# A change to a kernel

A Trainium2 kernel in Tile for eight cores. Each change is traced through the code before it is run; then its result is given, and at the end why.

## The inputs

From the reference program:

~~~python
kernel_name = 'mk_adaln_d1_jaxref_r8_a389e4'
~~~

The reference program's inputs, by name, type and shape, before any split over the cores:

~~~text
L0_attn_x: bfloat16 [16, 512, 128]
L0_attn_wq: bfloat16 [128, 128]
L0_attn_bq: bfloat16 [128]
L0_attn_wk: bfloat16 [128, 128]
L0_attn_bk: bfloat16 [128]
L0_attn_wv: bfloat16 [128, 128]
L0_attn_bv: bfloat16 [128]
L0_attn_wo: bfloat16 [128, 128]
L0_attn_bo: bfloat16 [128]
L0_ffn_gate_w: bfloat16 [8, 128]
L0_ffn_w1: bfloat16 [8, 128, 128]
L0_ffn_w2: bfloat16 [8, 128, 128]
L0_ffn_w3: bfloat16 [8, 128, 128]
L0_ffn_w1s: bfloat16 [1, 128, 128]
L0_ffn_w2s: bfloat16 [1, 128, 128]
L0_ffn_w3s: bfloat16 [1, 128, 128]
L0_c: bfloat16 [16, 128]
L0_wmod: bfloat16 [128, 768]
~~~

## The kernel

This version passes the check below.

~~~python
from contextlib import ExitStack
from concourse import bass_isa, mybir
import concourse.bass as bass
import concourse.tile as tile
from concourse.libnrt import ArmIdentity
from concourse.replica_groups import get_dma_mask_from_physical
F32 = mybir.dt.float32
BF16 = mybir.dt.bfloat16
ACTF = mybir.ActivationFunctionType
ALU = mybir.AluOpType
AX = mybir.AxisListType
ET = mybir.EngineType
PSUM = bass.MemoryType.PSUM
NB = 2
S = 512
D = 128
H = 16
NW = 8
PAD = 32
NE = 8
BIG = -1.0e30
L_HI, L_LO = 1.0e28, 1.0e-30
SHIFT = 40.0
EPS = 1e-5
SCALE = 8 ** -0.5
NC = 8
ARMS = 256
def _chip(k):
    a = ArmIdentity(k, n=ARMS)
    return [m for m in range(ARMS) if m // 128 == k // 128 and ArmIdentity(m, n=ARMS).pa.rid == a.pa.rid]
_ROUTES = {}
def _route(k, rank):
    if (k, rank) not in _ROUTES:
        src = ArmIdentity(k, n=ARMS).pa
        to = next(a.pa for a in (ArmIdentity(m, n=ARMS) for m in _chip(k)) if a.logical % NC == rank)
        _ROUTES[k, rank] = to, (get_dma_mask_from_physical(src.phys, to.phys) if src.phys != to.phys else 0)
    return _ROUTES[k, rank]
def input_shard_spec():
    c8 = ("core_a", "core_b", "hbm")
    return {"L0_attn_x": (c8, None, None), "L0_c": (c8, None)}
def kernel(tc, ins, outs):
    with ExitStack() as ctx:
        _body(ctx, tc, tc.nc, ins, outs[0])
def _body(ctx, tc, nc, ins, out):
    ent = ctx.enter_context
    cst = ent(tc.tile_pool(name="cst", bufs=1))
    wk = ent(tc.tile_pool(name="wk", bufs=2))
    sp = ent(tc.tile_pool(name="sp", bufs=2, space=PSUM))
    mp = ent(tc.tile_pool(name="mp", bufs=2, space=PSUM))
    pp = ent(tc.tile_pool(name="pp", bufs=2, space=PSUM))
    V, A, T, G = nc.vector, nc.scalar, nc.tensor, nc.gpsimd
    def ct(name, shape, dt=BF16):
        return cst.tile(shape, dt, name=name)
    x = ins["L0_attn_x"]
    xl0 = ct("xl0", [128, 4, D])
    xt = [ct(f"xt{b}", [128, 4, D]) for b in range(NB)]
    cc_ = ct("cc", [128, 2])
    cols = ct("cols", [128, 4])
    gwT = ct("gwT", [128, 8])
    wmod = ct("wmod", [128, 768])
    wsq = ct("wsq", [128, 4, 128])
    w1 = ct("w1", [128, NE + 1, 128])
    w2 = ct("w2", [128, NE + 1, 128])
    w3 = ct("w3", [128, NE + 1, 128])
    ident = ct("ident", [128, 128])
    sel = ct("sel", [128, 64])
    amask = ct("amask", [128, 3, 128])
    bmask = ct("bmask", [128, 8, 64])
    hmask = ct("hmask", [128, 8], F32)
    hmaskw = ct("hmaskw", [128, 8, 64])
    ones1 = ct("ones1", [1, 128])
    onesq = ct("onesq", [128, 128])
    zer = ct("zer", [128, 512])
    epst = ct("epst", [128, 1], F32)
    colf = ct("colf", [128, 4], F32)
    mod = ct("mod", [128, 6, 2], F32)
    gsc = ct("gsc", [128, 2, 2], F32)
    wT = ct("wT", [128, 4, 128])
    sc = ct("sc", [128, 2], F32)
    schi = ct("schi", [128, 2])
    sclo = ct("sclo", [128, 2])
    woG = [ct(f"woG{b}", [128, 128]) for b in range(NB)]
    w2G = [ct(f"w2G{b}", [128, NE + 1, 128]) for b in range(NB)]
    gbr = ct("gbr", [128, 2, 128])
    brow = [ct(f"brow{b}", [1, 128]) for b in range(NB)]
    hT = [ct(f"hT{b}", [128, S + 2 * PAD]) for b in range(NB)]
    kT = [ct(f"kT{b}", [128, S + 2 * PAD]) for b in range(NB)]
    q = [ct(f"q{b}", [128, S]) for b in range(NB)]
    qx = [ct(f"qx{b}", [128, NW, 8, 64]) for b in range(NB)]
    vt = [ct(f"vt{b}", [128, NW, 8, 18]) for b in range(NB)]
    onz = [ct(f"onz{i}", [128, 2, 8, 16]) for i in range(2)]
    rla = ct("rla", [128, NB, NW, 8], F32)
    oT = [ct(f"oT{b}", [128, S]) for b in range(NB)]
    y = [ct(f"y{b}", [128, 4, 128], F32) for b in range(NB)]
    h2T = [ct(f"h2T{b}", [128, 4, 128]) for b in range(NB)]
    gg = [ct(f"gg{b}", [128, 4, 2, 128]) for b in range(NB)]
    gT = [ct(f"gT{b}", [128, 2, 512]) for b in range(NB)]
    gbs = [ct(f"gbs{b}", [128, NE + 1, 512]) for b in range(NB)]
    xg = [ct(f"xg{b}", [128, NE + 1, 512]) for b in range(NB)]
    ob = [ct(f"ob{b}", [128, 4, 128]) for b in range(NB)]
    xh = {k: ct(f"xh{k}", [128, 4, 128]) for k in ("a0", "a1", "m0", "m1")}
    st = {k: ct(f"st{k}", [128, 4, 6], F32) for k in xh}
    mv = {k: ct(f"mv{k}", [128, 4, 2], F32) for k in xh}
    rs = {k: ct(f"rs{k}", [128, 4], F32) for k in xh}
    nm = {k: ct(f"nm{k}", [128, 4], F32) for k in xh}
    def dma(o, i):
        nc.sync.dma_start(out=o, in_=i)
    def loads():
        xa = x[0].rearrange("(j p) d -> p j d", p=128)
        dma(xl0[:, 0:2], xa[:, 0:2])
        dma(cc_[:], ins["L0_c"].rearrange("b d -> d b"))
        dma(wmod[:, 0:256], ins["L0_wmod"][:, 0:256])
        dma(xl0[:, 2:4], xa[:, 2:4])
        dma(wsq[:, 0, :], ins["L0_attn_wq"][:, :])
        dma(wsq[:, 1, :], ins["L0_attn_wk"][:, :])
        dma(cols[:, 0:1], ins["L0_attn_bq"].rearrange("(d o) -> d o", o=1))
        dma(cols[:, 1:2], ins["L0_attn_bk"].rearrange("(d o) -> d o", o=1))
        dma(wsq[:, 2, :], ins["L0_attn_wv"][:, :])
        dma(xt[1][:], x[1].rearrange("(p j) d -> p j d", j=4))
        dma(wmod[:, 256:768], ins["L0_wmod"][:, 256:768])
        dma(wsq[:, 3, :], ins["L0_attn_wo"][:, :])
        dma(cols[:, 2:3], ins["L0_attn_bv"].rearrange("(d o) -> d o", o=1))
        dma(cols[:, 3:4], ins["L0_attn_bo"].rearrange("(d o) -> d o", o=1))
        dma(xt[0][:], x[0].rearrange("(p j) d -> p j d", j=4))
        dma(gwT[:], ins["L0_ffn_gate_w"].rearrange("e d -> d e"))
        for t, n in ((w1, "w1"), (w3, "w3"), (w2, "w2")):
            dma(t[:, 0, :], ins["L0_ffn_" + n + "s"][0])
            dma(t[:, 1:9, :], ins["L0_ffn_" + n].rearrange("e d h -> d e h"))
    def consts1():
        V.memset(zer[:], 0.0)
        V.memset(epst[:], EPS)
        G.memset(ident[:], 0.0)
        G.affine_select(out=ident[:], in_=ident[:], pattern=[[-1, 128]], compare_op=ALU.not_equal,
                        fill=1.0, base=0, channel_multiplier=1)
        V.memset(ones1[:], 1.0)
        V.memset(onesq[:], 1.0)
        V.memset(amask[:, 1, :], SHIFT / SCALE / -BIG)
        V.tensor_tensor(sel[:], ident[:, 0:64], ident[:, 64:128], ALU.add)
        V.tensor_scalar(bmask[:], sel[:].unsqueeze(1).to_broadcast([128, 8, 64]), BIG, None, ALU.mult)
        for hb in (0, 64):
            am = amask[hb:hb + 64, 1, :]
            G.affine_select(out=am, in_=am, pattern=[[1, 128]], compare_op=ALU.is_ge,
                            fill=1.0, base=0, channel_multiplier=-1)
            G.affine_select(out=am, in_=am, pattern=[[-1, 128]], compare_op=ALU.is_ge,
                            fill=1.0, base=64, channel_multiplier=1)
        for t in (hT[0], kT[0]):
            G.memset(t[:, 0:PAD], 0.0)
            G.memset(t[:, PAD + S:], 0.0)
        G.tensor_copy(amask[:, 0, :], amask[:, 1, :])
        G.memset(amask[:, 0, 0:32], 1.0)
        G.tensor_copy(amask[:, 2, :], amask[:, 1, :])
        G.memset(amask[:, 2, 96:128], 1.0)
        for b in range(NB):
            G.memset(vt[b][:, :, :, 16:17], 1.0)
            V.memset(gg[b][:], 0.0)
        for t in onz:
            G.memset(t[:], 0.0)
        for t in (hT[1], kT[1]):
            G.memset(t[:, 0:PAD], 0.0)
            G.memset(t[:, PAD + S:], 0.0)
    def consts2():
        V.tensor_reduce(hmask[:], sel[:].rearrange("p (j d) -> p j d", d=8), AX.X, ALU.add)
        V.tensor_copy(hmaskw[:], hmask[:].unsqueeze(2).to_broadcast([128, 8, 64]))
    def bn(k, src, js):
        for j in js:
            V.bn_stats(st[k][:, j, :], src[:, j, :])
    def aggr(k, js):
        for j in js:
            V.bn_aggr(mv[k][:, j, :], st[k][:, j, :])
    def rstd(k, js):
        sl = slice(js[0], js[-1] + 1)
        A.activation(rs[k][:, sl], mv[k][:, sl, 1], ACTF.Ln, bias=epst[:])
        A.activation(rs[k][:, sl], rs[k][:, sl], ACTF.Exp, scale=-0.5)
    nwt = {}
    def newton(k):
        if k not in nwt:
            nwt[k] = [ct(f"{n}{k}", [128, 4], F32) for n in ("nu", "num", "ny", "nt")]
        u, um, yy, t = nwt[k]
        I32 = mybir.dt.int32
        out = [
            lambda: V.tensor_scalar(u[:], mv[k][:, :, 1], EPS, None, ALU.add),
            lambda: V.tensor_scalar(um[:], u[:], -0.5, None, ALU.mult),
            lambda: V.tensor_scalar(t[:].bitcast(I32), u[:].bitcast(I32), 1, None, ALU.logical_shift_right),
            lambda: V.tensor_scalar(yy[:].bitcast(I32), t[:].bitcast(I32), -1, 0x5f3759df, ALU.mult, ALU.add),
        ]
        for i in range(3):
            dst = rs[k] if i == 2 else yy
            out += [
                lambda: V.tensor_tensor(t[:], yy[:], yy[:], ALU.mult),
                lambda: V.tensor_tensor(t[:], t[:], um[:], ALU.mult),
                lambda dst=dst: V.scalar_tensor_tensor(dst[:], t[:], 1.5, yy[:], ALU.add, ALU.mult),
            ]
        return out
    def norm_v(k, src, js):
        for j in js:
            V.tensor_scalar(xh[k][:, j, :], src[:, j, :], mv[k][:, j, 0:1], rs[k][:, j:j + 1],
                            ALU.subtract, ALU.mult)
    def norm_g(k, src, js):
        sl = slice(js[0], js[-1] + 1)
        G.tensor_tensor(nm[k][:, sl], mv[k][:, sl, 0], rs[k][:, sl], ALU.mult)
        G.tensor_scalar(nm[k][:, sl], nm[k][:, sl], -1.0, None, ALU.mult)
        for j in js:
            G.tensor_scalar(xh[k][:, j, :], src[:, j, :], rs[k][:, j:j + 1], nm[k][:, j:j + 1],
                            ALU.mult, ALU.add)
    def xposes(k, js):
        ps = mp.tile([128, 4, 128], BF16, name="xhT", tag="m")
        for j in js:
            T.transpose(ps[:, j, :], xh[k][:, j, :], ident[:])
        return ps
    def silu_c1():
        A.activation(sc[:], cc_[:], ACTF.Exp, scale=-1.0)
        V.tensor_scalar(sc[:], sc[:], 1.0, None, ALU.add)
    def silu_c2():
        V.reciprocal(sc[:], sc[:])
    def silu_c3():
        V.tensor_tensor(schi[:], sc[:], cc_[:], ALU.mult)
    def silu_c4():
        V.tensor_tensor(sc[:], sc[:], cc_[:], ALU.mult)
    def silu_c5():
        V.tensor_tensor(sclo[:], sc[:], schi[:], ALU.subtract)
    mod2 = []
    fil = []
    def fill(n):
        if not fil:
            fil.append(pp.tile([128, 512], F32, name="fil", tag="po"))
        for _ in range(n):
            T.matmul(fil[0][:], lhsT=zer[:, 0:128], rhs=zer[:], start=True, stop=True)
    def mod_mm(blks, parts, pool, tag):
        ps = pool.tile([128, 6, 2], F32, name="mod_ps", tag=tag)
        for blk in blks:
            for k, s in enumerate(parts):
                T.matmul(ps[:, blk, :], lhsT=wmod[:, blk * 128:(blk + 1) * 128], rhs=s[:],
                         start=k == 0, stop=k == len(parts) - 1)
        return ps
    def qkv_half(h):
        cs = slice(PAD + 256 * h, PAD + 256 * h + 256)
        pq = mp.tile([128, 256], F32, name="pqh", tag="m")
        pk = mp.tile([128, 256], F32, name="pkh", tag="m")
        T.matmul(pk[:], lhsT=wT[:, 1, :], rhs=hT[0][:, cs], start=True, stop=True)
        T.matmul(pq[:], lhsT=wT[:, 0, :], rhs=hT[0][:, cs], start=True, stop=True)
        V.tensor_scalar(kT[0][:, cs], pk[:], colf[:, 1:2], None, ALU.add)
        A.activation(q[0][:, 256 * h:256 * h + 256], pq[:], ACTF.Identity, bias=colf[:, 0:1])
    def v_mm(b, w0, w1_):
        pv = mp.tile([128, 4, 8, 16], F32, name="pvp", tag="m")
        for w in range(w0, w1_):
            T.matmul(pv[:, w - w0], lhsT=hT[b][:, 64 * w:64 * w + 128], rhs=wT[:, 2, :], start=True, stop=True)
        return pv
    def qx_w(b, w, eng=V):
        eng.tensor_tensor(qx[b][:, w], q[b][:, 64 * w:64 * w + 64].unsqueeze(1).to_broadcast([128, 8, 64]),
                          hmaskw[:], ALU.mult)
    ptile, po_t = {}, {}
    def qk(g):
        b, w = divmod(g, NW)
        s = sp.tile([128, 2, 512], F32, name="s", tag="s")
        var = 0 if w == 0 else (2 if w == NW - 1 else 1)
        for gr in range(2):
            r = slice(64 * gr, 64 * gr + 64)
            T.matmul(s[:, gr, :], lhsT=kT[b][r, 64 * w:64 * w + 128], rhs=qx[b][r, w], start=True, stop=False)
        for gr in range(2):
            r = slice(64 * gr, 64 * gr + 64)
            T.matmul(s[:, gr, :], lhsT=amask[r, var, :], rhs=bmask[r], start=False, stop=True)
        return s
    def qk_exp(g):
        s = qk(g)
        p = wk.tile([128, 1024], BF16, name="p", tag="p", bufs=4)
        A.activation(p[:], s[:], ACTF.Exp, scale=SCALE)
        ptile[g] = p
    def slow_window(g):
        s = qk(g)
        sb = wk.tile([128, 1024], F32, name="slow_s", tag="slow_s", bufs=1)
        mx = wk.tile([128, 1024], F32, name="slow_m", tag="slow_m", bufs=1)
        V.tensor_copy(sb[:], s[:].rearrange("p g n -> p (g n)"))
        G.partition_all_reduce(mx[:], sb[:], 128, bass_isa.ReduceOp.max)
        V.tensor_tensor(sb[:], sb[:], mx[:], ALU.subtract)
        p = wk.tile([128, 1024], BF16, name="p", tag="p", bufs=4)
        A.activation(p[:], sb[:], ACTF.Exp, scale=SCALE)
        ptile[g] = p
    def pv(g):
        b, w = divmod(g, NW)
        if w % 2 == 0:
            po_t[g // 2] = pp.tile([128, 2, 8, 17], F32, name="po", tag="po")
        po = po_t[g // 2]
        for i in range(8):
            T.matmul(po[:, w % 2, i, :], lhsT=ptile[g][:, 128 * i:128 * i + 128], rhs=vt[b][:, w, i, 0:17],
                     start=True, stop=True)
    def onorm(pr):
        b, w2_ = divmod(pr, 4)
        po = po_t[pr]
        r_ = rla[:, b, 2 * w2_:2 * w2_ + 2, :]
        V.reciprocal(r_, po[:, :, :, 16])
        on = onz[pr % 2]
        for hh in range(2):
            r = slice(64 * hh, 64 * hh + 64)
            V.tensor_tensor(on[r, :, :, 8 * hh:8 * hh + 8], po[r, :, :, 8 * hh:8 * hh + 8],
                            r_[r].unsqueeze(3).to_broadcast([64, 2, 8, 8]), ALU.mult)
    def otr(pr):
        b, w2_ = divmod(pr, 4)
        pt = mp.tile([128, 2, 64], F32, name="pt", tag="m")
        for wi in range(2):
            T.matmul(pt[:, wi, :], lhsT=onz[pr % 2][:, wi], rhs=sel[:], start=True, stop=True)
        V.tensor_copy(oT[b][:, 128 * w2_:128 * w2_ + 128], pt[:])
    wog = ct("wog", [128, 2, 128])
    dg = ct("dg", [128, 2, 128])
    bg = ct("bg", [128, 2])
    ga_ = ct("gabs", [128, 2, 2], F32)
    def gates0():
        V.tensor_copy(mod[:, 2:6, :], mod2[0][:, 2:6, :])
        V.tensor_copy(colf[:, 2:4], cols[:, 2:4])
        G.tensor_scalar(mod[:, 4, :], mod[:, 4, :], 1.0, None, ALU.add)
        gv = mod[:].rearrange("p (a k) b -> p a k b", k=3)[:, :, 2, :]
        G.tensor_scalar(gsc[:], gv, 0.0, 2.0, ALU.is_ge, ALU.mult)
        G.tensor_scalar(gsc[:], gsc[:], -1.0, None, ALU.add)
        G.tensor_tensor(ga_[:], gv, gsc[:], ALU.mult)
        G.tensor_scalar(ga_[:], ga_[:], 0.25, None, ALU.max)
        G.tensor_tensor(gsc[:], gsc[:], ga_[:], ALU.mult)
        for b in range(NB):
            G.tensor_scalar(wog[:, b, :], wsq[:, 3, :], gsc[:, 0, b:b + 1], 0.0, ALU.mult, ALU.add)
        G.tensor_tensor(bg[:], gsc[:, 0, :], colf[:, 3:4].to_broadcast([128, 2]), ALU.mult)
    def gates_dg():
        for b in range(NB):
            G.tensor_scalar(dg[:, b, :], ident[:], gsc[:, 1, b:b + 1], 0.0, ALU.mult, ALU.add)
    def gates1():
        wps = mp.tile([128, 2, 128], BF16, name="wps", tag="m")
        for b in range(NB):
            T.transpose(wps[:, b, :], wog[:, b, :], ident[:])
        for b in range(NB):
            V.tensor_copy(woG[b][:], wps[:, b, :])
    def gates2():
        bps = mp.tile([1, 2, 128], F32, name="bps", tag="m")
        for b in range(NB):
            T.matmul(bps[:, b, :], lhsT=cols[:, 2:3], rhs=woG[b][:], start=True, stop=False)
            T.matmul(bps[:, b, :], lhsT=bg[:, b:b + 1], rhs=ident[:], start=False, stop=True)
        for b in range(NB):
            V.tensor_copy(brow[b][:], bps[:, b, :])
    def gates3():
        gps = mp.tile([128, 2, 128], F32, name="gps", tag="m")
        T.matmul(gps[:], lhsT=onesq[:], rhs=dg[:], start=True, stop=True)
        V.tensor_copy(gbr[:], gps[:])
    def w2g(b):
        G.tensor_tensor(w2G[b][:], w2[:], gbr[:, b, :].unsqueeze(1).to_broadcast([128, NE + 1, 128]), ALU.mult)
    def attn_out(b):
        py = mp.tile([128, 4, 128], F32, name="py", tag="m")
        oTv = oT[b][:].rearrange("d (p j) -> d j p", j=4)
        T.matmul(py[:], lhsT=ones1[:], rhs=brow[b][:].unsqueeze(1).to_broadcast([1, 4, 128]), start=True, stop=False,
                 skip_group_check=True)
        for j in range(4):
            T.matmul(py[:, j, :], lhsT=oTv[:, j, :], rhs=woG[b][:], start=False, stop=True, skip_group_check=True)
        V.tensor_tensor(y[b][:], py[:], xt[b][:], ALU.add)
    def h2(b, ps):
        A.activation(h2T[b][:], ps[:], ACTF.Identity, bias=mod[:, 3, b:b + 1], scale=mod[:, 4, b:b + 1])
    rt = {}
    for b in range(NB):
        rt[b] = [ct(f"{n}{b}", [128, 4, 8], F32) for n in ("lgs", "m8", "e", "se", "tanh")] + [ct(f"ss{b}", [128, 4], F32)]
    def route1(b):
        lg = mp.tile([128, 4, 8], F32, name="lg", tag="m")
        for j in range(4):
            T.matmul(lg[:, j, :], lhsT=h2T[b][:, j, :], rhs=gwT[:], start=True, stop=True)
        lgs, m8, e, se, t, ss = rt[b]
        V.tensor_copy(lgs[:], lg[:])
        for j in range(4):
            V.max(m8[:, j, :], lgs[:, j, :])
        V.tensor_tensor(e[:], lgs[:], m8[:, :, 0:1].to_broadcast([128, 4, 8]), ALU.subtract)
    def route2(b, tanh):
        lgs, m8, e, se, t, ss = rt[b]
        if not tanh:
            A.activation(e[:], e[:], ACTF.Exp)
        else:
            A.activation(t[:], e[:], ACTF.Tanh, scale=-0.5)
            V.tensor_scalar(e[:], t[:], -1.0, 1.0, ALU.mult, ALU.add)
            V.tensor_scalar(t[:], t[:], 1.0, None, ALU.add)
            V.reciprocal(t[:], t[:])
            V.tensor_tensor(e[:], e[:], t[:], ALU.mult)
        V.tensor_tensor(se[:], lgs[:], m8[:, :, 1:2].to_broadcast([128, 4, 8]), ALU.is_ge)
        V.tensor_reduce(ss[:], e[:], AX.X, ALU.add)
        V.tensor_tensor(se[:], se[:], e[:], ALU.mult)
        V.reciprocal(ss[:], ss[:])
        V.tensor_tensor(gg[b][:].rearrange("p j h (i c) -> p j h i c", c=32)[:, :, :, :, 0],
                        se[:].rearrange("p j (h i) -> p j h i", h=2),
                        ss[:].unsqueeze(2).unsqueeze(3).to_broadcast([128, 4, 2, 4]), ALU.mult)
    def gate_rows(b):
        gp = mp.tile([128, 2, 4, 128], BF16, name="gp", tag="m")
        for h in range(2):
            for j in range(4):
                T.transpose(gp[:, h, j, :], gg[b][:, j, h, :], ident[:])
        V.tensor_copy(gT[b][:], gp[:].rearrange("p h j d -> p h (j d)"))
    def gate_bc(b, e):
        h, i = divmod(e - 1, 4)
        G.partition_broadcast(gbs[b][:, e, :], gT[b][32 * i:32 * i + 1, h, :])
    def xg_sb(b, e):
        V.tensor_tensor(xg[b][:, e], h2T[b][:].rearrange("p j d -> p (j d)"), gbs[b][:, e], ALU.mult)
    def mk_xg(b, e):
        gb = mp.tile([128, 4, 128], BF16, name="gb", tag="m")
        for j in range(4):
            T.transpose(gb[:, j, :], gg[b][:, j, (e - 1) // 4, 32 * ((e - 1) % 4):32 * ((e - 1) % 4) + 1].to_broadcast([128, 128]), ident[:])
        V.tensor_tensor(xg[b][:, e].rearrange("p (j d) -> p j d", j=4), h2T[b][:], gb[:], ALU.mult)
    aps, sls, a3s = {}, {}, {}
    def up(u, evac):
        b, e = divmod(u, NE + 1)
        a = sp.tile([128, 2, 512], F32, name="a", tag="s")
        rhs = h2T[b][:].rearrange("p j d -> p (j d)") if e == 0 else xg[b][:, e]
        T.matmul(a[:, 0, :], lhsT=w1[:, e, :], rhs=rhs, start=True, stop=True)
        T.matmul(a[:, 1, :], lhsT=w3[:, e, :], rhs=rhs, start=True, stop=True)
        sl = wk.tile([128, 512], BF16, name="sl", tag="sl", bufs=3)
        A.activation(sl[:], a[:, 0, :], ACTF.Silu)
        a3 = a[:, 1, :]
        if evac:
            a3t = wk.tile([128, 512], BF16, name="a3", tag="a3", bufs=3)
            A.copy(a3t[:], a3)
            a3 = a3t[:]
        sls[u], a3s[u] = sl, a3
    acc = {}
    prs = {}
    def prod(u):
        if u not in prs:
            prs[u] = wk.tile([128, 512], BF16, name="pr", tag="pr", bufs=4)
        V.tensor_tensor(prs[u][:], a3s[u], sls[u][:], ALU.mult)
    def down(u):
        b, e = divmod(u, NE + 1)
        pr = prs[u]
        if e == 0 and b not in acc:
            acc[b] = pp.tile([128, 4, 128], F32, name="acc", tag="po")
        for j in range(4):
            T.matmul(acc[b][:, j, :], lhsT=pr[:, 128 * j:128 * j + 128], rhs=w2G[b][:, e, :],
                     start=(e == 0 and j == 0), stop=(e == NE), skip_group_check=True)
    def fin(b):
        V.tensor_tensor(ob[b][:], acc[b][:], y[b][:], ALU.add)
    every = [ct(f"every{b}", [128, NC, 512]) for b in range(NB)]
    ov = out.rearrange("(r b) (p j) d -> b p r (j d)", b=2, j=4)
    def send(cc, b):
        for arm in tc.SwitchCoreId([ET.Pool], n=ARMS):
            rank = arm.logical % NC
            if rank:
                to, mask = _route(int(arm), 0)
                cc.remote_dma(every[b][:, rank, :], ob[b][:].rearrange("p j d -> p (j d)"),
                              remote_sem=cc.sems[b], pid=to.pnc, routing_id=to.rid, dma_engine_mask=mask)
            else:
                if b == 0:
                    cc.wait_entry_barrier(synchronizes=[every[0][:], every[1][:]])
                total = sum(_route(k, 0)[1].bit_count() for k in _chip(int(arm)) if k != int(arm))
                cc.wait_inc(cc.sems[b], total, acquire=[every[b][:, 1:, :]])
        nc.sync.dma_start(out=ov[b][:, 0:1, :], in_=ob[b][:].rearrange("p (o j) d -> p o (j d)", o=1))
        nc.sync.dma_start(out=ov[b][:, 1:, :], in_=every[b][:, 1:, :])
    with tc.manual_schedule(engines={ET.PE, ET.Activation, ET.DVE, ET.Pool, ET.SP}):
        A.preload_act_table_set("natural_log_exp_and_others")
        loads()
        consts1()
        AJ, BJ = (0, 1), (2, 3)
        bn("a0", xl0, AJ)
        silu_c1()
        aggr("a0", AJ)
        silu_c2()
        rstd("a0", AJ)
        silu_c3()
        norm_v("a0", xl0, AJ)
        bn("a0", xl0, BJ)
        aggr("a0", BJ)
        fill(8)
        ps = mod_mm((0, 1), (schi,), mp, "m")
        V.tensor_scalar(mod[:, 1, :], ps[:, 1, :], 1.0, None, ALU.add)
        V.tensor_copy(mod[:, 0, :], ps[:, 0, :])
        xA = xposes("a0", AJ)
        wps = sp.tile([128, 4, 128], BF16, name="wT_ps", tag="s")
        for i in range(2):
            T.transpose(wps[:, i, :], wsq[:, i, :], ident[:])
        fill(4)
        rstd("a0", BJ)
        A.activation(hT[0][:, PAD:PAD + 256], xA[:, 0:2, :], ACTF.Identity, bias=mod[:, 0, 0:1], scale=mod[:, 1, 0:1])
        V.tensor_copy(wT[:, 0:2, :], wps[:, 0:2, :])
        V.tensor_copy(colf[:, 0:2], cols[:, 0:2])
        norm_v("a0", xl0, BJ)
        consts2()
        qkv_half(0)
        xB = xposes("a0", BJ)
        T.transpose(wps[:, 2, :], wsq[:, 2, :], ident[:])
        silu_c4()
        qx_w(0, 0)
        silu_c5()
        for j in range(4):
            V.bn_stats(st["a1"][:, j, :], xt[1][:, j, :])
        mod2.append(mod_mm((2, 3, 4, 5), (schi, sclo), pp, "po"))
        fill(4)
        A.activation(hT[0][:, PAD + 256:PAD + 512], xB[:, 2:4, :], ACTF.Identity, bias=mod[:, 0, 0:1], scale=mod[:, 1, 0:1])
        qk_exp(0)
        qx_w(0, 1)
        V.tensor_copy(wT[:, 2, :], wps[:, 2, :])
        gates0()
        aggr("a1", (0, 1, 2, 3))
        qkv_half(1)
        pva = v_mm(0, 0, 3)
        qk_exp(1)
        V.tensor_copy(vt[0][:, 0:3, :, 0:16], pva[:, 0:3])
        for w in range(4, 8):
            qx_w(0, w, G)
        gates_dg()
        for b in range(NB):
            G.memset(every[b][:].bitcast(F32), 0.0)
        qx_w(0, 3)
        pvb = v_mm(0, 3, 7)
        V.tensor_copy(vt[0][:, 3:7, :, 0:16], pvb[:])
        pvc = v_mm(0, 7, 8)
        V.tensor_copy(vt[0][:, 7, :, 0:16], pvc[:, 0])
        J4 = (0, 1, 2, 3)
        xs = {}
        def b1_hT():
            A.activation(hT[1][:, PAD:PAD + S].rearrange("d (p j) -> d j p", j=4), xs["a1"][:], ACTF.Identity,
                         bias=mod[:, 0, 1:2], scale=mod[:, 1, 1:2])
        def b1_q():
            pq = mp.tile([128, 512], F32, name="pq", tag="m")
            T.matmul(pq[:], lhsT=wT[:, 0, :], rhs=hT[1][:, PAD:PAD + S], start=True, stop=True)
            A.activation(q[1][:], pq[:], ACTF.Identity, bias=colf[:, 0:1])
        def b1_k():
            pk = mp.tile([128, 512], F32, name="pk", tag="m")
            T.matmul(pk[:], lhsT=wT[:, 1, :], rhs=hT[1][:, PAD:PAD + S], start=True, stop=True)
            V.tensor_scalar(kT[1][:, PAD:PAD + S], pk[:], colf[:, 1:2], None, ALU.add)
        def b1_v(i):
            pvx = v_mm(1, 4 * i, 4 * i + 4)
            A.copy(vt[1][:, 4 * i:4 * i + 4, :, 0:16], pvx[:])
        def xp(k):
            xs[k] = xposes(k, J4)
        def qx1():
            for w in range(2, 8):
                qx_w(1, w, G)
            qx_w(1, 0)
            qx_w(1, 1)
        def lnstat(k, src):
            bn(k, src, J4)
            aggr(k, J4)
        viol = ct("viol", [128, 4], F32)
        violb = ct("violb", [128, 1])
        flag = ct("flag", [1, 1], mybir.dt.int32)
        def guard_flag():
            V.tensor_reduce(viol[:, 0:1], rla[:], AX.XYZ, ALU.max)
            V.tensor_reduce(viol[:, 1:2], rla[:], AX.XYZ, ALU.min)
            V.tensor_scalar(viol[:, 2:3], viol[:, 0:1], L_HI, None, ALU.is_gt)
            V.scalar_tensor_tensor(violb[:], viol[:, 1:2], L_LO, viol[:, 2:3], ALU.is_lt, ALU.add)
            fp = mp.tile([1, 1], F32, name="fp", tag="m")
            T.matmul(fp[:], lhsT=violb[:], rhs=onesq[:, 0:1], start=True, stop=True)
            V.tensor_copy(flag[:], fp[:])
        mid = {
            0: [lambda: qx_w(0, 2)],
            6: [lambda: rstd("m0", J4), lambda: norm_v("m0", y[0], J4)],
            7: [lambda: h2(0, xs["m0"])],
        }
        extra = {
            0: [lambda: rstd("a1", J4), lambda: norm_v("a1", xt[1], J4)],
            1: [lambda: xp("a1"), b1_hT, gates1],
            2: [b1_q, b1_k, qx1, gates2],
            3: [lambda: b1_v(0), lambda: b1_v(1), gates3, lambda: w2g(0), lambda: w2g(1)],
            5: [lambda: attn_out(0), lambda: lnstat("m0", y[0])],
            6: [lambda: xp("m0")],
            7: [lambda: route1(0), lambda: route2(0, False)],
        }
        for i in range(9):
            if 0 < i < 8:
                qk_exp(2 * i)
            for f in mid.get(i, []):
                f()
            if i >= 2:
                otr(i - 2)
            if 0 < i < 8:
                qk_exp(2 * i + 1)
            if i >= 1:
                pv(2 * i - 2)
                pv(2 * i - 1)
                onorm(i - 1)
            for f in extra.get(i, []):
                f()
        cc = ctx.enter_context(tc.collective(replica_groups=[list(range(NC))],
                                             shared_outs=[every[0][:], every[1][:]], sems=2))
        NU = 2 * (NE + 1)
        EV = lambda u: u < 9 or u % 3 == 1
        def early_experts():
            up(0, EV(0))
            mk_xg(0, 1)
            prod(0)
            up(1, EV(1))
            mk_xg(0, 2)
        guard_flag()
        early_experts()
        otr(7)
        gate_rows(0)
        attn_out(1)
        prod(1)
        down(0)
        for e in range(3, 9):
            gate_bc(0, e)
        bad = nc.values_load(flag[0:1, 0:1], engines=[ET.PE, ET.Activation, ET.DVE, ET.Pool], min_val=0, max_val=512)
        with tc.If(bad > 0, preferred_fallthrough_block=False):
            for g in range(16):
                slow_window(g)
                pv(g)
                if g % 2:
                    onorm(g // 2)
                    otr(g // 2)
            attn_out(0)
            attn_out(1)
            lnstat("m0", y[0])
            for f in newton("m0"):
                f()
            norm_v("m0", y[0], J4)
            xp("m0")
            h2(0, xs["m0"])
            route1(0)
            route2(0, True)
            early_experts()
            gate_rows(0)
            prod(1)
            down(0)
            for e in range(3, 9):
                gate_bc(0, e)
        nt = newton("m1")
        lnstat("m1", y[1])
        work = {
            1: nt[0:7],
            2: nt[7:] + [lambda: norm_v("m1", y[1], J4)],
            3: [lambda: xp("m1")],
            4: [lambda: h2(1, xs["m1"]), lambda: route1(1)],
            5: [lambda: route2(1, True), lambda: gate_rows(1)] + [lambda e=e: gate_bc(1, e) for e in range(3, 9)],
        }
        xg_sb(0, 3)
        for u in range(1, NU + 1):
            if u + 1 < NU:
                up(u + 1, EV(u + 1))
            if u < NU:
                n = u + 3
                if n < NU and n % 9 != 0:
                    (mk_xg if n % 9 < 3 else xg_sb)(*divmod(n, 9))
                if u > 1:
                    prod(u)
            for f in work.get(u, []):
                f()
            if u > 1:
                down(u - 1)
            if u - 1 == 8:
                fin(0)
                send(cc, 0)
        fin(1)
        send(cc, 1)
~~~

## The check

Each version is built for the chip and then run in the instruction-level simulator with its race detector on. The run must end, and the outputs must be finite and agree with the reference within bounds. A version can fail by a data race, a semaphore race, a deadlock, NaN or inf, wrong values, a read of memory that it has not written, or a refusal by the build. The simulator fills memory that was never written with NaN and refuses most reads of bytes that still belong to an earlier tile. Tile gives a tile its slot at its first write; tiles of one tag take their slots in the order in which the code first writes them, while other ready work may be reordered; a deadlock over slots is found when the kernel is built.

## Change 1, to the kernel above

~~~diff
--- before.py
+++ after.py
@@ -46,8 +46,8 @@
     cst = ent(tc.tile_pool(name="cst", bufs=1))
     wk = ent(tc.tile_pool(name="wk", bufs=2))
     sp = ent(tc.tile_pool(name="sp", bufs=2, space=PSUM))
-    mp = ent(tc.tile_pool(name="mp", bufs=2, space=PSUM))
-    pp = ent(tc.tile_pool(name="pp", bufs=2, space=PSUM))
+    mp = ent(tc.tile_pool(name="mp", bufs=3, space=PSUM))
+    pp = ent(tc.tile_pool(name="pp", bufs=1, space=PSUM))
     V, A, T, G = nc.vector, nc.scalar, nc.tensor, nc.gpsimd
     def ct(name, shape, dt=BF16):
         return cst.tile(shape, dt, name=name)
@@ -219,12 +219,10 @@
     def silu_c5():
         V.tensor_tensor(sclo[:], sc[:], schi[:], ALU.subtract)
     mod2 = []
-    fil = []
     def fill(n):
-        if not fil:
-            fil.append(pp.tile([128, 512], F32, name="fil", tag="po"))
+        f = mp.tile([128, 512], F32, name="fil", tag="m")
         for _ in range(n):
-            T.matmul(fil[0][:], lhsT=zer[:, 0:128], rhs=zer[:], start=True, stop=True)
+            T.matmul(f[:], lhsT=zer[:, 0:128], rhs=zer[:], start=True, stop=True)
     def mod_mm(blks, parts, pool, tag):
         ps = pool.tile([128, 6, 2], F32, name="mod_ps", tag=tag)
         for blk in blks:
@@ -418,7 +416,8 @@
         b, e = divmod(u, NE + 1)
         pr = prs[u]
         if e == 0 and b not in acc:
-            acc[b] = pp.tile([128, 4, 128], F32, name="acc", tag="po")
+            acc[b] = (pp.tile([128, 4, 128], F32, name="acc", tag="po") if b == 0 else
+                      mp.tile([128, 4, 128], F32, name="acc", tag="m"))
         for j in range(4):
             T.matmul(acc[b][:, j, :], lhsT=pr[:, 128 * j:128 * j + 128], rhs=w2G[b][:, e, :],
                      start=(e == 0 and j == 0), stop=(e == NE), skip_group_check=True)
@@ -440,7 +439,7 @@
                 cc.wait_inc(cc.sems[b], total, acquire=[every[b][:, 1:, :]])
         nc.sync.dma_start(out=ov[b][:, 0:1, :], in_=ob[b][:].rearrange("p (o j) d -> p o (j d)", o=1))
         nc.sync.dma_start(out=ov[b][:, 1:, :], in_=every[b][:, 1:, :])
-    with tc.manual_schedule(engines={ET.PE, ET.Activation, ET.DVE, ET.Pool, ET.SP}):
+    with tc.manual_schedule(engines={ET.PE, ET.Activation, ET.Pool, ET.SP}):
         A.preload_act_table_set("natural_log_exp_and_others")
         loads()
         consts1()
@@ -477,7 +476,7 @@
         silu_c5()
         for j in range(4):
             V.bn_stats(st["a1"][:, j, :], xt[1][:, j, :])
-        mod2.append(mod_mm((2, 3, 4, 5), (schi, sclo), pp, "po"))
+        mod2.append(mod_mm((2, 3, 4, 5), (schi, sclo), mp, "m"))
         fill(4)
         A.activation(hT[0][:, PAD + 256:PAD + 512], xB[:, 2:4, :], ACTF.Identity, bias=mod[:, 0, 0:1], scale=mod[:, 1, 0:1])
         qk_exp(0)
@@ -548,7 +547,8 @@
             3: [lambda: b1_v(0), lambda: b1_v(1), gates3, lambda: w2g(0), lambda: w2g(1)],
             5: [lambda: attn_out(0), lambda: lnstat("m0", y[0])],
             6: [lambda: xp("m0")],
-            7: [lambda: route1(0), lambda: route2(0, False)],
+            7: [lambda: route1(0)],
+            8: [lambda: onorm(7), lambda: route2(0, False)],
         }
         for i in range(9):
             if 0 < i < 8:
@@ -562,7 +562,8 @@
             if i >= 1:
                 pv(2 * i - 2)
                 pv(2 * i - 1)
-                onorm(i - 1)
+                if i < 8:
+                    onorm(i - 1)
             for f in extra.get(i, []):
                 f()
         cc = ctx.enter_context(tc.collective(replica_groups=[list(range(NC))],
@@ -582,8 +583,7 @@
         attn_out(1)
         prod(1)
         down(0)
-        for e in range(3, 9):
-            gate_bc(0, e)
+        fill(6)
         bad = nc.values_load(flag[0:1, 0:1], engines=[ET.PE, ET.Activation, ET.DVE, ET.Pool], min_val=0, max_val=512)
         with tc.If(bad > 0, preferred_fallthrough_block=False):
             for g in range(16):
@@ -606,8 +606,8 @@
             gate_rows(0)
             prod(1)
             down(0)
-            for e in range(3, 9):
-                gate_bc(0, e)
+        for e in range(3, 9):
+            gate_bc(0, e)
         nt = newton("m1")
         lnstat("m1", y[1])
         work = {
~~~

### Trace

1. The diff, hunk by hunk.
 - Pools: `mp` goes from 2 to 3 buffers and `pp` from 2 to 1. `sp` is untouched.
 - `fill`: the cached `fil` tile in `pp`/"po" becomes a new `mp`/"m" tile per call.
 - `down`: `acc[0]` stays in `pp`/"po"; `acc[1]` moves to `mp`/"m".
 - `manual_schedule`: `ET.DVE` is dropped.
 - `mod_mm((2, 3, 4, 5), ...)`: moves from `pp`/"po" to `mp`/"m".
 - `extra`: `route2(0, False)` moves from entry 7 to entry 8, behind `onorm(7)`; the loop skips its own `onorm` at i = 8.
 - Before the If: the six `gate_bc` calls become `fill(6)`.
 - After the If: `gate_bc` is dedented out of the If body.

2. PSUM space. An `sp` tile [128, 2, 512] F32 is 4096 B per partition, two banks, so 2 buffers take 4 banks. The `mp` maximum is 512 F32 or 2048 B, one bank, so 3 buffers take 3. The `pp` maximum is `acc`, 4·128·4 = 2048 B, and `po` is 2·8·17·4 = 1088 B, so 1 buffer takes 1. The sum is 4 + 3 + 1 = 8 banks. The Trainium skill gives 8 banks of 2 KiB per partition in its page on PSUM, so the space fits exactly.

3. `fill` in "m". Does a filler tile hold a slot too long? Its only accessors are the matmuls of that call on `f[:]`, and nothing reads it. It can be released once those matmuls finish. Each call writes a fresh tile with `start=True`, and both operands are slices of `zer`, which `V.memset(zer[:], 0.0)` writes. Harmless.

4. The opening, with three "m" slots. First writes in order: `f` (fill 8), `ps`, `xA`, `f` (fill 4), `pk`, `pq`, `xB`, `mod2`, `f`, and so on.
 - The second `f` takes the first `f`'s slot.
 - `pk` follows the release of `ps`, whose readers are the two V instructions writing `mod[:, 1, :]` and `mod[:, 0, :]`, both written before `xposes`.
 - `pq` follows the release of `xA`, read by the `hT[0][:, PAD:PAD + 256]` activation, written ahead of `qkv_half(0)`.
 - `xB`, `mod2[0]` and the third `f` make three at most. `f` ends by itself, `xB` ends with the second `hT[0]` activation, and `mod2[0]` ends at `V.tensor_copy(mod[:, 2:6, :], mod2[0][:, 2:6, :])` in `gates0`.
 All these readers come before `qkv_half(1)` asks for more. No cycle is found here.

5. `po` in one slot during the main loop. At i = 1, `pv(0)` first writes `po_t[0]`, `pv(1)` fills its second half and `onorm(0)` reads it. At i = 2, `pv(2)` needs the slot, and `onorm(0)` is already written and does not depend on `pv(2)`. At i = 7, `pv(12)` waits for `onorm(5)`, and at i = 8 `pv(14)` waits for `onorm(6)`. `onorm(7)` comes from `extra[8]`, after `pv(15)`. Each wait has a reader ahead of it in the code, so the loop runs with less overlap but without a cycle.

6. DVE outside the manual order. Can a V instruction now run before its data? The accesses are all on Tile's tiles, and Tile tracks read-after-write and write-after-read on them and generates the semaphores. For example, `onorm(7)` still depends on the `po_t[7]` matmuls, and `guard_flag` reads `rla` after the `V.reciprocal(r_, ...)` that fills it. The change adds freedom but removes no dependency.

7. `route2` at entry 8. `route1(0)` at i = 7 writes `e`, `lgs` and `m8`; `route2(0, False)` at i = 8 reads them. `gg[0]` is then written before `mk_xg(0, 1)` and `gate_rows(0)`. The order holds.

8. `gate_bc` after the If. It reads `gT[0]`, written by `gate_rows(0)` before the If and again inside it. It writes `gbs[0][:, 3..8]`, and the first reader is `xg_sb(0, 3)`, which follows. Every read has a writer on both branches.

9. `acc[1]` in "m". It is first written at u = 10 by `down(9)` and lives until `fin(1)`. Two slots are left for `gb`, `gp`, `xhT` and `lg`, which each have their readers directly behind them. That is the number the old `mp` had for those uses.

10. `acc[0]` in a one-slot "po". Before the If the code calls `down(0)`. With b = 0, e = 0 it runs `acc[b] = (pp.tile(...) if b == 0 ...` and the four matmuls write it, so it takes its slot here. The slot is free to take: `po_t[7]` was last read by `onorm(7)` at i = 8. When does `acc[0]` give it back? Its accessors go on after the If: `down(1)` at u = 2 through `down(8)` at u = 9, and then `V.tensor_tensor(ob[b][:], acc[b][:], y[b][:], ALU.add)` in `fin(0)`. Its release depends on all of these.

11. Who asks for "po" between? Inside `with tc.If(bad > 0, ...)` the loop calls `slow_window(g)` and `pv(g)`. At g = 0, `w % 2 == 0`, so `po_t[g // 2] = pp.tile([128, 2, 8, 17], F32, name="po", tag="po")` makes a new tile, first written by the `pv(0)` matmuls. It needs a slot of `pp`/"po". In the old code two slots served: one for `acc[0]` and the other passed along `po_t[0]`…`po_t[7]`. Now the single slot belongs to `acc[0]`.

12. Could `acc[0]` end early or be renewed in the If? The `down(0)` inside the body tests `b not in acc`; `acc` already holds key 0, so the same tile is written again and no new one is made. It is therefore accessed inside the If and after it. Could `fin(0)` move ahead of `pv(0)`? It follows the If, which Tile schedules as a discrete unit that outside instructions cannot enter, and PE is in the manual order, with `down(1)` after the block. So `po_t[0]` waits for the release of `acc[0]`, the release waits for `fin(0)`, and `fin(0)` waits for the block containing `po_t[0]`.

13. Does it matter that `bad` is normally 0 at run time? The slots are assigned when the kernel is built, for the instructions of both branches. The cycle is in the traced code whether or not the branch is taken, and a deadlock over slots is found at the build.

14. Weighing. Steps 2 to 9 leave nothing open on the printed lines. Steps 10 to 12 give a cycle on the only "po" slot that holds on every schedule and is met before any simulation. The forecast is a deadlock found by the build, at the first `po` tile of the slow path.

Verdict before the run: it deadlocks (chance of passing: 4 in 100).

### Result

The version deadlocked.

~~~text
concourse.bass_interp.DeadlockException: Deadlock detected!
Tile po_907 (needed by I-908, InstMatmult from kernel.py::282) is waiting for a slot of tag 'po' (without tag= or offset=, a tile's tag is its name) of pool 'pp' (bufs=1); all of that tag's slots are held by acc_869.
If the tiles on a line above must be live at the same time, raise bufs= for their tag or give some of them another tag.
Core 0, ins I-909, InstMatmult from kernel.py::282 deadlocked waiting for instruction I-908, InstMatmult from kernel.py::282 to start in instruction I-909
Core 0, ins I-910, InstMatmult from kernel.py::282 deadlocked waiting for instruction I-908, InstMatmult from kernel.py::282 to start in instruction I-910
Core 0, ins I-912, InstMatmult from kernel.py::282 deadlocked waiting for instruction I-909, InstMatmult from kernels/tile_own_5
~~~

## Trying a fix

Steps 10 to 12 found this: acc_869 is `acc[0]`, holding the only slot of 'po' in 'pp' (bufs=1), and po_907, first written by I-908, is the slow path's first `po`. The core lines only follow I-908; the last is cut. Across the If, `acc[0]` needs another tag's slot.

~~~diff
--- before.py
+++ after.py
@@ -417,5 +417,5 @@
         pr = prs[u]
         if e == 0 and b not in acc:
-            acc[b] = (pp.tile([128, 4, 128], F32, name="acc", tag="po") if b == 0 else
+            acc[b] = (pp.tile([128, 4, 128], F32, name="acc", tag="po") if b == 1 else
                       mp.tile([128, 4, 128], F32, name="acc", tag="m"))
         for j in range(4):
~~~

`acc[0]` now holds one of three "m" slots until `fin(0)`, leaving two, the old count for `pt`, `py`, `xhT`, `lg`, `gb` and `gp`; `fill(6)` frees its tile by itself. The slow path passes the "po" slot along through `onorm`, and `acc[1]` takes it at u = 10. PSUM stays at eight banks. The remaining risk is a fault hidden behind the build, chiefly from DVE outside the manual order. Chance of passing: 88 in 100.

The patched version passed the check.

The run confirms that the build orders the code and that the outputs pass; the patched version was not run on a chip. The patch cures the fault: `acc[0]` no longer holds the slot that the slow path needs. It swaps the change's places for the two accumulators and gives up one "m" slot until `fin(0)`. Slow-path `po` tiles drawn from "m" are another place to mend, which no run tested.

## Why change 1 failed

The rule that decides the case, stated by the message, is that tiles of one tag that are live at the same time need as many slots as there are tiles. A tile written before the If, accessed inside it and read after it counts beside every tile of its tag first written inside. The usually untaken branch counts too, since its instructions are ordered at the build. Before the change `bufs=2` protected these lines: one slot served `acc[0]` and the other the `po` tiles.

On a chip. The build stops while the instructions are being ordered, so no program exists and nothing reaches a chip.

The trace in hindsight. Steps 10 to 12 decide it, and both runs bear them out: with `acc[0]` moved to "m" the build succeeds. Step 9 is false where it says "Two slots are left for `gb`, `gp`, `xhT` and `lg`". In the failing version `acc[1]` is first written at u = 10, while `xhT`, `lg` and `gp` for batch 1 come at u = 3, 4 and 5, and the last `mk_xg` calls, n = 10 and 11, at u = 7 and 8. After u = 10 no new "m" tile is requested. In the patched version it is `acc[0]` that leaves two "m" slots, and those sufficed. The patched version keeps the pool sizes and DVE outside the manual order, and both pass the check there. No second fault was named.

To carry over. When a change lowers the `bufs` of a PSUM pool and the tiles live across an `If` are accessed inside it too, count for each tag those tiles and add the most tiles first written inside it that must be live at one time, untaken branch included; the total must fit the slots.
